# A change to a kernel

A Trainium2 kernel in raw Bass. Each change is traced through the code before it is run; then its result is given, and at the end why.

## The inputs

From the reference program:

~~~python
kernel_name = 'mk_adaln_d2_jaxref_r4_631f07'
~~~

The reference program's inputs, by name, type and shape:

~~~text
L0_attn_X: float32 [2, 2048, 256]
L0_attn_W_q: float32 [512, 256]
L0_attn_W_k: float32 [512, 256]
L0_attn_W_v: float32 [512, 256]
L0_attn_W_o: float32 [256, 512]
L0_attn_lambda_q1: float32 [16, 16]
L0_attn_lambda_k1: float32 [16, 16]
L0_attn_lambda_q2: float32 [16, 16]
L0_attn_lambda_k2: float32 [16, 16]
L0_attn_rms_scale: float32 [32]
L0_ffn_wg: float32 [256, 8]
L0_ffn_w1: float32 [8, 256, 512]
L0_ffn_w3: float32 [8, 256, 512]
L0_ffn_w2: float32 [8, 512, 256]
L0_c: float32 [2, 256]
L0_wmod: float32 [256, 1536]
L1_attn_wq: float32 [256, 256]
L1_attn_bq: float32 [256]
L1_attn_wk: float32 [256, 256]
L1_attn_bk: float32 [256]
L1_attn_wv: float32 [256, 256]
L1_attn_bv: float32 [256]
L1_attn_wo: float32 [256, 256]
L1_attn_bo: float32 [256]
L1_ffn_wg: float32 [256, 8]
L1_ffn_w1: float32 [8, 256, 1024]
L1_ffn_w2: float32 [8, 1024, 256]
L1_c: float32 [2, 256]
L1_wmod: float32 [256, 1536]
~~~

## The kernel

This version passes the check below. Parts that the changes do not touch are left out, as marked.

~~~python
from contextlib import ExitStack
import concourse.bass as bass
from concourse import mybir
F32 = mybir.dt.float32
BF16 = mybir.dt.bfloat16
I32 = mybir.dt.int32
ALU = mybir.AluOpType
ACT = mybir.ActivationFunctionType
AX = mybir.AxisListType
ds = bass.ds
P = 128
B, N, D = 2, 2048, 256
# ... lines 13 to 15 left out
GROUP = 512
# ... lines 17 to 19 left out
DV = 32
DH = 16
DQ = H * DV
# ... lines 23 to 58 left out
def wait_apart(engine, sem, value, passed):
    engine.wait_ge(sem, value)
    engine.sem_inc(passed, 1)
class Counted:
    def __init__(self, engine, sem, base=0):
        self.engine, self.sem, self.base, self.n = engine, sem, base, 0
    def then(self, instruction):
        self.n += 1
        instruction.then_inc(self.sem, 1)
        self.engine.wait_ge(self.sem, self.base + self.n)
    def then_apart(self, instruction, passed):
        self.n += 1
        instruction.then_inc(self.sem, 1)
        wait_apart(self.engine, self.sem, self.base + self.n, passed)
# ... lines 73 to 75 left out
        sb = self.sb
# ... lines 77 to 84 left out
    def sb(self, name, shape, dtype):
        return self.ctx.enter_context(self.nc.sbuf_tensor(name, shape, dtype))
# ... lines 87 to 90 left out
class stage(ExitStack):
# ... lines 92 to 94 left out
    def sb(self, n, shape, dtype):
        return self.enter_context(self.nc.sbuf_tensor(f"{self.name}_{n}", shape, dtype))
    def ps(self, n, shape, dtype=F32):
        return self.enter_context(self.nc.psum_tensor(f"{self.name}_{n}", shape, dtype))
    def sem(self, n):
        self.sems.append(self.enter_context(self.nc.semaphore(f"{self.name}_{n}")))
        return self.sems[-1]
# ... lines 102 to 104 left out
    def clear(self):
        with self.nc.Block() as block:
            @block.gpsimd
            def _(pool):
                for sem in self.sems:
                    pool.sem_clear(sem)
def setup(nc, core, X, consts, cT, wmod):
    with stage(nc, "setup") as s:
# ... lines 113 to 121 left out
        x_in, small_in, w_in, c_exp, steps, silu_ok, row_ok, row_used, pre_ok = (
            s.sem(n) for n in ("x_in", "small_in", "w_in", "c_exp_ok", "setup_steps", "silu_ok", "row_ok",
# ... lines 124 to 213 left out
def project0(nc, core, wT, qk_parts, v_rows):
    with stage(nc, "project0") as s:
# ... lines 216 to 221 left out
        SLOTS = 4
# ... lines 223 to 226 left out
        RING = 6
        ps_o = [s.ps(f"ps_o{i}", [P, GROUP]) for i in range(RING)]
        QK = 2 * DQ // P
        OUTS = QK + GT
        names = ("w_in", "steps", "var_ok", "std_ok", "normed_ok", "turned", "hT_ok",
                 "out_ok", "out_used", "hi_ok", "rest_ok", "mid_ok", "parts_ok")
        (w_in, steps, var_ok, std_ok, normed_ok, turned, hT_ok, out_ok, out_used, hi_ok,
         rest_ok, mid_ok, parts_ok) = (s.sem(n) for n in names)
        stored = [s.sem(f"stored{i}") for i in range(SLOTS)]
        v_stored = s.sem("v_stored")
# ... lines 237 to 239 left out
        def _(sp):
# ... lines 241 to 243 left out
            for slot in range(SLOTS):
                sp.sem_inc(stored[slot], 16)
            sp.sem_inc(v_stored, 16)
            for b in range(B):
                with sp.Fori(b * NG, (b + 1) * NG) as g:
                    at = sp.snap((g - b * NG) * GROUP)
                    for o in range(QK):
                        which, head = o // 4, b * H + (o % 4) * 4
                        wait_apart(sp, parts_ok, g * QK + o + 1 + SLOTS, core.passed)
# ... lines 253 to 258 left out
            for slot in range(SLOTS):
                sp.wait_ge(stored[slot], (B * NG * QK // SLOTS + 1) * 16)
        @block.scalar
        def _(act):
# ... lines 263 to 265 left out
            def step(b, g, next_b, after):
                act.wait_ge(turned, g + 1)
                act.wait_ge(out_ok, g * OUTS + 1)
# ... lines 269 to 271 left out
                for o in range(QK + 1):
                    if o < QK:
                        act.wait_ge(out_ok, g * OUTS + o + 2)
                        act.wait_ge(stored[o % SLOTS], (g * (QK // SLOTS) + o // SLOTS + 1) * 16)
                        act.activation(parts[:, o % SLOTS, 0], ps_o[o % RING][:], ACT.Copy).then_inc(hi_ok, 1)
                    if o > 0:
                        slot = (o - 1) % SLOTS
                        act.wait_ge(rest_ok, g * QK + o + 2)
                        act.activation(parts[:, slot, 1], rest[:, slot], ACT.Copy).then_inc(mid_ok, 1)
# ... lines 281 to 285 left out
        def _(pool):
            pool.sem_inc(parts_ok, SLOTS)
            def step(b, g, next_b, after):
                for o in range(QK):
                    pool.wait_ge(mid_ok, g * QK + o + 1)
                    pool.tensor_tensor(parts[:, o % SLOTS, 2], rest[:, o % SLOTS], parts[:, o % SLOTS, 1],
                                       ALU.subtract).then_inc(parts_ok, 1)
            run_ahead(pool, step)
        @block.vector
        def _(dve):
            dve.sem_inc(rest_ok, 2)
            dve.sem_inc(out_used, GT)
            def norm(g):
                chain = Counted(dve, steps, g * NORM_LINKS)
                group_norm(dve, chain, core, g, mv, stats, rstd, normed, var_ok, std_ok, None).then_inc(normed_ok, 1)
            def step(b, g, next_b, after):
                for o in range(QK):
                    dve.wait_ge(hi_ok, g * QK + o + 1)
                    dve.wait_ge(parts_ok, g * QK + o + 1)
                    dve.tensor_tensor(rest[:, o % SLOTS], ps_o[o % RING][:], parts[:, o % SLOTS, 0], ALU.subtract)\
                        .then_inc(rest_ok, 1)
                if after is not None:
                    norm(after)
                dve.wait_ge(v_stored, g * 16 + 16)
                for j in range(GT):
                    o = QK + j
                    dve.wait_ge(out_ok, g * OUTS + o + 2)
                    dve.tensor_copy(v[:, j], ps_o[o % RING][:]).then_inc(out_used, 1)
            norm(0)
            run_ahead(dve, step)
        @block.tensor
        def _(pe):
            pe.sem_inc(out_ok, 1)
            pe.wait_ge(w_in, 48)
            def turn(g):
                pe.wait_ge(normed_ok, g + 1)
                for k in range(DC):
                    for j in range(GT):
                        last = pe.transpose(ps_t[:, k, j * P:(j + 1) * P], normed[:, j, k * P:(k + 1) * P],
                                            core.c("ident"))
                last.then_inc(turned, 1)
            def step(b, g, next_b, after):
                pe.wait_ge(hT_ok, (g + 1) * DC)
                for o in range(OUTS):
                    if after is not None and o == OUTS - 2:
                        turn(after)
                    if o < 2:
                        pe.wait_ge(rest_ok, g * QK + o + 1)
                    elif o < RING:
                        pe.wait_ge(out_used, g * GT + o - 1)
                    else:
                        pe.wait_ge(rest_ok, g * QK + o - RING + 3)
                    for k in range(DC):
                        if o < QK:
                            last = pe.matmul(ps_o[o % RING][:], w[:, o // 4, k, (o % 4) * P:(o % 4 + 1) * P],
                                             hT[:, k], start=(k == 0), stop=(k == DC - 1))
                        else:
                            j = o - QK
                            last = pe.matmul(ps_o[o % RING][:], hT[:, k, j * P:(j + 1) * P], w[:, 2, k],
                                             start=(k == 0), stop=(k == DC - 1))
                    last.then_inc(out_ok, 1)
            turn(0)
            run_ahead(pe, step)
STRIPS = ((0, 0), (1, 1), (2, 0), (0, 1), (0, 2), (1, 0))
RUNS = (((0, 0, 3), (3, 0, 1), (4, 0, 2)), ((0, 0, 2), (2, 0, 3), (5, 0, 1)))
assert all([strip[which] for strip in STRIPS] == [part + n for _, part, count in RUNS[which] for n in range(count)]
           for which in range(2))
STACK = len(STRIPS) * DH
WITH_MAX = STACK + 3
HEADS = B * H
Q_TILES = N // GROUP
K_TILES = N // P
TURNS = tuple(range(Q_TILES))
STEPS = [(turn, tq, kb) for turn, tq in enumerate(TURNS) for kb in range(GT * (tq + 1))]
QUAD = 4
MAXIMA = [(a, jq, c) for a in range(2) for jq in range(K_TILES) for c in range(jq // GT + 1)]
FIRST_MAX, LAST_MAX, TURN_MAX = 2, 32, 32
def is_first(head):
    return isinstance(head, int) and head == 0
STACKS = 3
class Head:
    def __init__(self, i, n):
        self.n, self.at, self.round = STACKS * i + n, n % STACKS, i + n // STACKS
def attention0(nc, core, qk_parts, v_rows, oT, sums):
    with stage(nc, "attention0") as s:
        RING_P, RING_S, RING_M, RING_O = 2 * QUAD, 3, 3, 2
        qs = [s.sb(f"q_stack{i}", [P, 2, N], BF16) for i in range(STACKS)]
# ... lines 373 to 379 stand in the diff
        zeros = s.sb("zeros", [P, P + GROUP], BF16)
        chunk_max = s.sb("chunk_max", [P, 2, K_TILES, Q_TILES], F32)
        neg_max = s.sb("neg_max", [P, 2 * K_TILES], F32)
        max_parts = s.sb("max_parts", [2 * K_TILES, 3, P], BF16)
        max_rest = s.sb("max_rest", [2 * K_TILES, P], F32)
        ps_s = [s.ps(f"ps_s{i}", [P, GROUP]) for i in range(RING_S)]
        ps_m = [s.ps(f"ps_m{i}", [P, GROUP]) for i in range(RING_M)]
# ... lines 387 to 395 stand in the diff
        block = s.engines()
        N_STEPS, N_MAX = len(STEPS), len(MAXIMA) + 1
        LOADS = len(RUNS[0]) + len(RUNS[1]) + 1
        QUADS = N_STEPS // QUAD
        LAST = [k for k, (_, tq, kb) in enumerate(STEPS) if kb == GT * (tq + 1) - 1]
        def left(k):
            _, tq, kb = STEPS[k]
            return max(0, kb * P - tq * GROUP)
        def width(m):
            a, jq, c = MAXIMA[m]
            return min(GROUP, (jq + 1) * P - c * GROUP)
        def maxima_at(k, alone):
            if alone:
                return range(len(MAXIMA)) if k == 0 else ()
            if not FIRST_MAX <= k < LAST_MAX:
                return ()
            work = [2 * GROUP + left(m) for m in range(FIRST_MAX, LAST_MAX)]
            before, at = sum(work[:k - FIRST_MAX]), work[k - FIRST_MAX]
            return range(before * len(MAXIMA) // sum(work), (before + at) * len(MAXIMA) // sum(work))
        def ends(k, after):
            for turn, end in enumerate(LAST):
                if end + after == k:
                    return turn, False
                if end + after == k + N_STEPS:
                    return turn, True
            return None
        def run(engine, step):
            def heads(i, n, rest):
                step(*(Head(i, n + ahead) if ahead < rest else None for ahead in range(3)))
            rounds = (HEADS - 2) // STACKS - 1
            step(None, Head(0, 0), Head(0, 1))
            heads(0, 0, 3)
            with engine.Fori(0, rounds) as i:
                for n in range(1, 1 + STACKS):
                    heads(i, n, 3)
            for n in range(1 + STACKS * rounds, HEADS):
                heads(0, n, HEADS - n)
        @block.sync
        def _(sp):
            def load(to):
                nx = to.n if isinstance(to.n, int) else sp.snap(to.n)
                for which, stack in ((0, qs[to.at]), (1, ks[to.at])):
                    for strip, part, count in RUNS[which]:
                        sp.dma_start(stack[strip * DH:(strip + count) * DH].rearrange("p a t -> p (a t)"),
                                     qk_parts[part:part + count, which, ds(nx, 1)].rearrange(
                                         "s n (d a) t -> s (n d) (a t)", a=2)).then_inc(loaded[to.at], 16)
                sp.dma_start(vh[to.at][:], v_rows[:, ds(nx, 1)].rearrange("(k p) n e -> p k (n e)", p=P))\
                    .then_inc(loaded[to.at], 16)
            def step(head, after, later):
                if head is None:
                    load(after)
                if later is not None:
                    if head is not None and not is_first(head.n):
                        wait_apart(sp, score_ok, head.n * 2 * N_STEPS, core.passed)
                        wait_apart(sp, values_ok, head.n * N_STEPS, core.passed)
                    load(later)
                for turn in range(Q_TILES):
                    if head is not None and not (is_first(head.n) and turn == 0):
                        store(head.n, turn)
                if after is not None:
                    wait_apart(sp, parts_ok, after.n + 1, core.passed)
                    for part in range(3):
                        sp.dma_start(qs[after.at][STACK + part:STACK + part + 1].rearrange(
                            "p a (j t) -> p (a j) t", t=P), max_parts[:, part]).then_inc(parts_in, 16)
                else:
                    store(head.n + 1, 0)
            def store(head, turn):
                tile, slot = TURNS[turn - 1], (turn - 1) % RING_O
                h = head - 1 if turn == 0 else head
                h = h if isinstance(h, int) else sp.snap(h)
                for done, stored, to, results in ((out_ok, out_stored, oT, out[:, slot]),
                                                  (l_taken, total_stored, sums, total[0:P:DV, slot])):
                    wait_apart(sp, done, head * Q_TILES + turn + 1, core.passed)
                    sp.dma_start(to[ds(h, 1), :, tile * GROUP:(tile + 1) * GROUP].rearrange("n e t -> (n e) t"),
                                 results).then_inc(stored[slot], 16)
            for slot in range(RING_O):
                sp.sem_inc(out_stored[slot], 16)
                sp.sem_inc(total_stored[slot], 16)
            sp.sem_inc(parts_in, 48)
            run(sp, step)
            for slot in range(RING_O):
                sp.wait_ge(out_stored[slot], 16 * (1 + HEADS * Q_TILES // RING_O))
                sp.wait_ge(total_stored[slot], 16 * (1 + HEADS * Q_TILES // RING_O))
        @block.gpsimd
        def _(pool):
            def step(head, after, later):
                if head is not None:
                    for k in range(1, N_STEPS, 2):
                        pool.wait_ge(values_ok, head.n * N_STEPS + k + 1)
                        to, lo = (k - 1) % RING_P, left(k)
                        pool.tensor_tensor(probs[:, to, :, lo:], probs[:, to, :, lo:], probs[:, k % RING_P, :, lo:],
                                           ALU.add).then_inc(pair_ok, 1)
# ... lines 488 to 502 stand in the diff
                    act.wait_ge(total_stored[slot], ((head * Q_TILES + turn) // RING_O + 1) * 16)
                else:
                    act.wait_ge(total_stored[slot], (head * (Q_TILES // RING_O) + turn // RING_O + 1) * 16)
                act.wait_ge(ones_ok, head * QUADS + (LAST[turn] + 1) // QUAD + 2)
                act.activation(total[:, slot], ps_l[:], ACT.Copy).then_inc(l_taken, 1)
            def step(at_head, after, later):
                if at_head is None:
                    return
                head = at_head.n
                for k in range(N_STEPS):
                    ended = ends(k, 2)
                    if ended and not (ended[1] and is_first(head)):
                        take_values(head - 1 if ended[1] else head, ended[0])
                    ended = ends(k, QUAD + 1)
                    if ended and not (ended[1] and is_first(head)):
                        take_total(head - 1 if ended[1] else head, ended[0])
                    for a in range(2):
                        act.wait_ge(score_ok, head * 2 * N_STEPS + 2 * k + a + 1)
                        if k % QUAD == 0 and a == 0:
                            act.wait_ge(ones_ok, head * QUADS + k // QUAD + 1)
                        act.activation(probs[:, k % RING_P, a, left(k):], ps_s[(2 * k + a) % RING_S][:, left(k):],
                                       ACT.Exp, scale=float(DH) ** -0.5).then_inc(prob_ok, 1)
                if after is None:
                    take_values(head, Q_TILES - 1)
                    take_total(head, Q_TILES - 1)
            run(act, step)
        @block.vector
        def _(dve):
            for i in range(STACKS):
                dve.memset(ks[i][STACK:P], 1.0)
                dve.memset(qs[i][STACK:P], 0.0)
            dve.memset(zeros[:], 0.0)
            dve.memset(chunk_max[:], -3.0e38).then_inc(ready, 1)
            dve.sem_inc(max_used, RING_M)
            dve.sem_inc(out_ok, 1)
            dve.wait_ge(ready, 1)
            def maxima(after, items):
                for m in items:
                    a, jq, c = MAXIMA[m]
                    dve.wait_ge(max_ok, after * N_MAX + m + 1)
                    last = dve.tensor_reduce(chunk_max[:, a, jq, c:c + 1], ps_m[m % RING_M][:, 0:width(m)], AX.X,
                                             ALU.max)
                    last.then_inc(max_used, 1)
                    if m == len(MAXIMA) - 1:
                        dve.wait_ge(max_used, after * N_MAX + m + 1 + RING_M)
                        dve.tensor_reduce(neg_max[:], chunk_max[:].rearrange("p a j c -> p (a j) c"), AX.X, ALU.max,
                                          negate=True).then_inc(neg_ok, 1)
                        chain = Counted(dve, steps, after * 2)
                        m = len(MAXIMA)
                        psum = ps_m[m % RING_M][0:2 * K_TILES, 0:P]
                        dve.wait_ge(max_ok, after * N_MAX + m + 1)
                        dve.wait_ge(parts_in, (after + 1) * 48)
                        chain.then(dve.tensor_copy(max_parts[:, 0], psum))
                        dve.tensor_tensor(max_rest[:], psum, max_parts[:, 0], ALU.subtract).then_inc(max_used, 1)
                        dve.wait_ge(max_used, after * N_MAX + m + 1 + RING_M)
                        chain.then(dve.tensor_copy(max_parts[:, 1], max_rest[:]))
                        dve.tensor_tensor(max_parts[:, 2], max_rest[:], max_parts[:, 1], ALU.subtract)\
# ... lines 560 to 569 stand in the diff
                for k in range(N_STEPS):
                    ended = ends(k, 3)
                    if head is not None and ended and not (ended[1] and is_first(head)):
                        add_halves(head - 1 if ended[1] else head, ended[0])
                    if after is not None:
                        maxima(after, maxima_at(k, head is None))
                if head is not None and after is None:
                    add_halves(head, Q_TILES - 1)
            run(dve, step)
        @block.tensor
        def _(pe):
            pe.sem_inc(ones_ok, 2)
            pe.wait_ge(ready, 1)
            def score(head, at, k, a):
                _, tq, kb = STEPS[k]
                lo, n = left(k), 2 * k + a
                psum = ps_s[n % RING_S]
                if n >= RING_S:
                    pe.wait_ge(prob_ok, head * 2 * N_STEPS + n - RING_S + 1)
                elif not is_first(head):
                    pe.wait_ge(prob_ok, head * 2 * N_STEPS - (n == 0))
                diagonal = kb * P >= tq * GROUP
                last = pe.matmul(psum[:, lo:], ks[at][0:WITH_MAX, a, kb * P:(kb + 1) * P],
                                 qs[at][0:WITH_MAX, a, tq * GROUP + lo:(tq + 1) * GROUP], start=True,
                                 stop=not diagonal)
                if diagonal:
                    last = pe.matmul(psum[:, lo:lo + P], core.ident_bf[:], core.mask_k_bf[:], start=False, stop=True)
                last.then_inc(score_ok, 1)
            def clear(psum):
                pe.matmul(psum[:], zeros[:, 0:P], zeros[:, P:], start=True, stop=False)
            def values(head, at, k):
# ... lines 601 to 607 stand in the diff
                    for a in range(2):
                        strip, lo = (n * 2 + a) * DV, left(k + n)
                        last = pe.matmul(ps_o[strip:strip + DV, lo:], vh[at][:, kb + n],
                                         probs[:, (k + n) % RING_P, a, lo:], start=tq > 0 and kb == 0,
                                         stop=kb == GT * (tq + 1) - 2, tile_position=(0, strip))
                last.then_inc(values_ok, 2)
            def ones(head, quad):
                turn, tq, kb = STEPS[quad * QUAD]
                pe.wait_ge(pair_ok, head * (N_STEPS // 2) + (quad + 1) * (QUAD // 2))
                if kb == 0:
                    pe.wait_ge(l_taken, head * Q_TILES + turn + 1)
                    if tq == 0:
                        clear(ps_l)
                for pair in range(QUAD // 2):
                    k = quad * QUAD + 2 * pair
                    for a in range(2):
                        strip = (2 * pair + a) * DV
                        last = pe.matmul(ps_l[strip:strip + DV, left(k):], core.c("ones")[:, 0:DV],
                                         probs[:, k % RING_P, a, left(k):], start=tq > 0 and kb == 0,
                                         stop=kb == GT * tq, tile_position=(0, strip))
                last.then_inc(ones_ok, 1)
            def maxima(after, at, items):
                for m in items:
                    a, jq, c = MAXIMA[m]
                    w = width(m)
                    diagonal = c == jq // GT
                    pe.wait_ge(max_used, after * N_MAX + m + 1)
                    last = pe.matmul(ps_m[m % RING_M][:, 0:w], qs[at][0:STACK, a, jq * P:(jq + 1) * P],
                                     ks[at][0:STACK, a, c * GROUP:c * GROUP + w], start=True, stop=not diagonal)
                    if diagonal:
                        last = pe.matmul(ps_m[m % RING_M][:, w - P:w], core.ident_bf[:], core.mask_q_bf[:],
                                         start=False, stop=True)
                    last.then_inc(max_ok, 1)
            def turn_maxima(after):
                m = len(MAXIMA)
                pe.wait_ge(neg_ok, after + 1)
                pe.wait_ge(max_used, after * N_MAX + m + 1)
                pe.transpose(ps_m[m % RING_M][0:2 * K_TILES, 0:P], neg_max[:], core.c("ident")).then_inc(max_ok, 1)
            def step(at_head, next_head, later):
                if at_head is None:
                    pe.wait_ge(loaded[0], LOADS * 16)
                    maxima(0, 0, range(len(MAXIMA)))
                    turn_maxima(0)
                    return
                head, at = at_head.n, at_head.at
                after, other = (None, None) if next_head is None else (next_head.n, next_head.at)
                if is_first(head):
                    pe.wait_ge(parts_in, (head + 2) * 48)
                    for n in range(RING_S):
                        score(head, at, n // 2, n % 2)
                score(head, at, 1, 1)
                for k in range(0, N_STEPS, 2):
                    items = [] if after is None else [*maxima_at(k, False), *maxima_at(k + 1, False)]
                    if after is not None and k == FIRST_MAX:
                        pe.wait_ge(loaded[other], (next_head.round + 1) * (LOADS * 16))
                    more = k + 2 < N_STEPS
                    if more:
                        score(head, at, k + 2, 0)
                        score(head, at, k + 2, 1)
                    third = -(-len(items) // 3)
                    maxima(after, other, items[:third])
                    if more:
                        score(head, at, k + 3, 0)
                    elif after is not None:
                        pe.wait_ge(parts_in, (after + 2) * 48)
                        score(after, other, 0, 0)
                    values(head, at, k)
                    if not more and after is not None:
                        score(after, other, 0, 1)
                        score(after, other, 1, 0)
                    maxima(after, other, items[third:2 * third])
                    if more:
                        score(head, at, k + 3, 1)
                    maxima(after, other, items[2 * third:])
                    if k >= QUAD and k % QUAD == 0:
                        ones(head, k // QUAD - 1)
                    elif k == 0 and not is_first(head):
                        ones(head - 1, QUADS - 1)
                    if after is not None and k == TURN_MAX:
                        turn_maxima(after)
# ... lines 688 to 690 left out
def attention0_out(nc, core, oT, sums, lambdas, rms_scale, woT):
    with stage(nc, "out0") as s:
# ... lines 693 to 700 left out
        two = s.sb("two", [P, GT, H, 2, DV], F32)
        o = [s.sb(f"o{i}", [P, GT, H, DV], F32) for i in range(2)]
        gate = s.sb("gate", [P, B * NG // 2, D], F32)
        square = s.sb("square", [P, GT, H, DV], F32)
# ... lines 705 to 707 left out
        ps_h = [s.ps(f"ps_h{i}", [P, H, 2, DV]) for i in range(2)]
# ... lines 709 to 713 left out
        (w_in, lam_prod, lam_exp, lam_ok, w_ok, recip_ok, steps, l_steps, turned_l, turned_h, two_ok, sub_ok, square_ok,
         mean_ok, root_ok, o_ok, turned_o, oT_ok, y_ok, x_ok) = (s.sem(n) for n in names)
        loaded = [s.sem(f"loaded{i}") for i in range(2)]
# ... lines 717 to 727 left out
        def _(sp):
# ... lines 729 to 732 left out
            for strip in range(P // DV):
                sp.dma_start(scale[strip * DV:(strip + 1) * DV], rms_scale.rearrange("(d a) -> d a", a=1))\
# ... lines 735 to 749 left out
        def _(act):
            act.wait_ge(lam_prod, 1)
            act.activation(lam_two[:], lam_two[:], ACT.Exp).then_inc(lam_exp, 1)
            def step(now, after, at, pair):
# ... lines 754 to 757 left out
                for j in range(GT):
                    act.wait_ge(y_ok, now * GT + j + 1)
                    act.wait_ge(turned_o, now * GT + j + 1)
                    act.activation(oT_sb[:, j % 2], ps_t[:], ACT.Copy).then_inc(oT_ok, 1)
# ... lines 762 to 775 left out
        def _(dve):
# ... lines 777 to 794 left out
            def norm(now, at):
                dve.wait_ge(steps, (now + 1) * GT)
                dve.tensor_scalar(mean[at][:], mean[at][:], 1.0 / DV, LN_EPS, ALU.mult, ALU.add).then_inc(mean_ok, 1)
# ... lines 798 to 800 left out
                for j in range(GT):
                    dve.tensor_tensor(o[at][:, j], o[at][:, j], mean[at][:, j].unsqueeze(2)
                                      .broadcast_to([P, H, DV]), ALU.mult).then_inc(o_ok, 1)
# ... lines 804 to 810 left out
            def normalise(after, j):
                dve.wait_ge(turned_h, after * GT + j + 2 + GT)
                dve.tensor_tensor(two[:, j].rearrange("p h a d -> p (h a) d"),
                                  ps_h[j % 2][:].rearrange("p h a d -> p (h a) d"),
                                  recip[:, j].rearrange("p h a -> p (h a)").unsqueeze(2)
                                  .broadcast_to([P, 2 * H, DV]), ALU.mult).then_inc(two_ok, 1)
# ... lines 817 to 840 left out
        def _(pe):
# ... lines 842 to 850 left out
            def turn(after, place, j):
# ... lines 852 to 862 left out
            def step(now, after, at, pair):
                if after is not None:
                    turn_totals(after, 1 - at, pair + at)
                    turn(after, 1 - at, 0)
                    turn(after, 1 - at, 1)
                if now is not None:
                    turn_back(now, 0, at)
                for j in range(GT):
                    if after is not None and j + 2 < GT:
                        turn(after, 1 - at, j + 2)
# ... lines 873 to 883 left out
def gates(nc, core, layer, wg, h_rows, scores):
    with stage(nc, f"gates{layer}") as s:
# ... lines 886 to 897 left out
        (w_in, steps, var_ok, std_ok, h_ok, turned, hT_ok, logits_ok, soft, exp_ok,
         scores_out) = (s.sem(n) for n in names)
        stored = [s.sem(f"stored{i}") for i in range(2)]
# ... lines 901 to 927 left out
        def _(act):
# ... lines 929 to 932 left out
            def copy(g, at):
                act.wait_ge(logits_ok, g + 1)
                act.wait_ge(turned, g + 3)
                act.activation(hT[:], ps_t[at][:], ACT.Copy).then_inc(hT_ok, 1)
# ... lines 937 to 1008 left out
def listing0(nc, core, place, slots):
    chunks = CAP0 // P
    with stage(nc, "list0") as s:
# ... lines 1012 to 1022 left out
        steps, marks_ok, zero_ok, low_ok, low_used, done = (s.sem(n) for n in (
# ... lines 1024 to 1068 left out
def route0(nc, core, scores, place):
    TOP_BIT = 29
    ROUNDS = (TOP_BIT + 1) // 2
    with stage(nc, "route0") as s:
# ... lines 1073 to 1076 left out
        add = s.sb("add", [P, NE], I32)
# ... lines 1078 to 1089 left out
        steps, count_ok, total_ok, mask_ok, sums_ok = (s.sem(n) for n in (
# ... lines 1091 to 1165 left out
def experts0(nc, core, h_rows, slots, w1, w3, w2, added):
# ... lines 1167 to 1170 left out
    with stage(nc, "experts0") as s:
# ... lines 1172 to 1186 left out
        names = ("zero_ok", "zero_out", "index_ok", "score_ok", "scaled_ok", "turned", "xT_ok", "up_ok",
                 "silu_ok", "hid_ok", "down_ok", "out_ok", "out_free", "scattered")
        (zero_ok, zero_out, index_ok, score_ok, scaled_ok, turned, xT_ok, up_ok, silu_ok, hid_ok, down_ok,
         out_ok, out_free, scattered) = (s.sem(n) for n in names)
        w_in = [s.sem(f"w_in{i}") for i in range(2)]
        gathered = [s.sem(f"gathered{i}") for i in range(2)]
# ... lines 1193 to 1211 left out
        def _(pool):
            pool.sem_inc(out_free, 2)
            def step(now, after):
# ... lines 1215 to 1227 left out
                if now is not None:
                    wait_apart(pool, out_ok, (now.u + 2) * 2, core.passed)
# ... lines 1230 to 1238 left out
        def _(act):
            act.sem_inc(out_ok, 2)
            def step(now, after):
# ... lines 1242 to 1245 left out
                if after is not None:
                    act.wait_ge(turned, after.u + 2)
                    act.activation(xT[after.part][:], ps_t[:], ACT.Copy).then_inc(xT_ok, 1)
                if now is not None:
                    act.wait_ge(out_free, now.u + 1)
                    for n in range(2):
                        act.wait_ge(down_ok, now.u * 2 + n + 1)
                        act.activation(out[now.part][:, 2 * n:2 * n + 2], ps_y[n][:], ACT.Copy).then_inc(out_ok, 1)
# ... lines 1254 to 1276 left out
        def _(pe):
            pe.sem_inc(turned, 1)
            def step(now, after):
# ... lines 1280 to 1297 left out
                if now is not None:
                    pe.wait_ge(hid_ok, (now.u + 1) * MC + 2)
                    for n in range(2):
                        pe.wait_ge(out_ok, now.u * 2 + n + 1)
# ... lines 1302 to 1307 left out
def project1(nc, core, added, wq, wk, wv, bq, bk, bv, qT, kT, v):
    with stage(nc, "project1") as s:
# ... lines 1310 to 1321 left out
        QK = 2 * DC
        VO = GT // 2
        ps_o = [s.ps(f"ps_o{i}", [P, GROUP]) for i in range(QK + VO)]
        names = ("w_in", "steps", "var_ok", "std_ok", "gated_ok", "normed_ok", "turned", "hT_ok", "out_ok",
                 "split_ok", "exp_ok", "sum_ok", "v_ok")
        (w_in, steps, var_ok, std_ok, gated_ok, normed_ok, turned, hT_ok, out_ok, split_ok, exp_ok, sum_ok,
         v_ok) = (s.sem(n) for n in names)
        extra_in = s.sem("extra_in")
# ... lines 1330 to 1347 left out
        def _(act):
# ... lines 1349 to 1351 left out
            def modulate(b, g):
                act.wait_ge(turned, g + 1)
                act.wait_ge(out_ok, g * (QK + VO) + 1)
# ... lines 1355 to 1378 left out
        def _(dve):
# ... lines 1380 to 1391 left out
            def step(b, g, next_b, after):
                for o in range(QK):
                    dve.wait_ge(out_ok, g * (QK + VO) + o + 2)
                    dve.wait_ge(sum_ok, g * QK + o + 1)
                    column = bias[:, o // DC, o % DC:o % DC + 1]
                    dve.tensor_scalar(low[:, o], ps_o[o][:], column, 0.0, ALU.add, ALU.min)
                    dve.tensor_scalar(high[:, o], ps_o[o][:], column, 0.0, ALU.add, ALU.max).then_inc(split_ok, 1)
                    if o == 0 and after is not None:
                        norm(next_b, after)
                for n in range(VO):
                    dve.wait_ge(out_ok, g * (QK + VO) + QK + n + 2)
                    dve.tensor_tensor(v[:, ds(g * GT + 2 * n, 2), :],
                                      ps_o[QK + n][:].rearrange("p (j d) -> p j d", j=2),
# ... lines 1405 to 1408 left out
        def _(pe):
            pe.sem_inc(out_ok, 1)
            pe.wait_ge(w_in, 6 * 16)
            def turn(g):
# ... lines 1413 to 1418 left out
            def step(b, g, next_b, after):
                pe.wait_ge(hT_ok, (g + 1) * DC)
                for o in range(QK):
                    pe.wait_ge(split_ok, g * QK + o + 1)
                    for k in range(DC):
                        last = pe.matmul(ps_o[o][:], w[:, o // DC, k, (o % DC) * P:(o % DC + 1) * P], hT[:, k],
                                         start=(k == 0), stop=(k == DC - 1))
                    last.then_inc(out_ok, 1)
                for n in range(VO):
                    if after is not None and n == VO - 1:
                        turn(after)
                    pe.wait_ge(v_ok, g * VO + n + 1)
                    for j in range(2):
                        for k in range(DC):
                            t = 2 * n + j
                            last = pe.matmul(ps_o[QK + n][:, j * D:(j + 1) * D], hT[:, k, t * P:(t + 1) * P],
                                             w[:, 2, k], start=(k == 0), stop=(k == DC - 1))
                    last.then_inc(out_ok, 1)
            turn(0)
            run_ahead(pe, step)
def linear1(nc, core, wo, bo, qT, kT, v):
# ... lines 1440 to 1442 left out
    with stage(nc, "linear1") as s:
# ... lines 1444 to 1461 left out
        ps_o = ps_tok[:, 0:DC * P // 32].rearrange("p (k n) e -> p k (n e)", k=DC)
        ps_x = s.ps("ps_x", [P, 2, D])
        names = ("w_in", "ready", "copied", "q_ok", "a_ok", "masked_ok", "k_turned", "k_ok", "out_ok", "outT_ok",
                 "state_in", "state_ok", "turned", "den_ok", "o_ok", "o_turned", "oT_ok", "y_ok", "y_sum", "y_done",
                 "x_ok")
        (w_in, ready, copied, q_ok, a_ok, masked_ok, k_turned, k_ok, out_ok, outT_ok, state_in, state_ok, turned,
         den_ok, o_ok, o_turned, oT_ok, y_ok, y_sum, y_done, x_ok) = (s.sem(n) for n in names)
# ... lines 1469 to 1505 left out
        def _(act):
            def step(b, old, now, new, newer, at):
                if now is not None:
                    act.wait_ge(turned, now + 1)
                    act.wait_ge(out_ok, now + 1)
                    act.activation(outT[:], ps_out[:], ACT.Copy).then_inc(outT_ok, 1)
                if old is not None:
                    act.wait_ge(y_ok, old + 1)
                    act.wait_ge(o_turned, old + 1)
                    act.activation(oT[:], ps_o, ACT.Copy).then_inc(oT_ok, 1)
                if new is not None:
                    act.wait_ge(k_turned, new + 1)
                    act.activation(k_tok[1 - at][:], ps_x[:, 0].rearrange("p (g t) -> p g t", g=HG), ACT.Copy)\
# ... lines 1519 to 1521 left out
        def _(dve):
# ... lines 1523 to 1527 left out
            def first(b):
                if b > 0:
                    dve.wait_ge(out_ok, b * CHUNKS)
# ... lines 1531 to 1566 left out
        def _(pe):
# ... lines 1568 to 1576 left out
            def step(b, old, now, new, newer, at):
# ... lines 1578 to 1585 left out
                if now is not None:
# ... lines 1587 to 1597 left out
                    last.then_inc(out_ok, 1)
# ... lines 1599 to 1604 left out
                if old is not None:
                    pe.wait_ge(o_ok, old + 1)
                    for k in range(DC):
                        last = pe.transpose(ps_o[:, k], o[:, 8 * k:8 * k + 8].rearrange("p h e -> p (h e)"),
# ... lines 1609 to 1632 left out
def route1(nc, core, scores, source, weight):
    with stage(nc, "route1") as s:
# ... lines 1635 to 1642 left out
        steps, mask_ok, sums_ok = (s.sem(n) for n in ("steps", "mask_ok", "sums_ok"))
# ... lines 1644 to 1675 left out
def listing1(nc, core, source, slots):
    COLS = NE * CAP1 // P
    PART = T // 4
    with stage(nc, "list1") as s:
# ... lines 1680 to 1689 left out
        steps, marks_ok, low_ok, done = (s.sem(n) for n in ("steps", "marks_ok", "low_ok", "done"))
# ... lines 1691 to 1722 left out
def experts1(nc, core, h_rows, slots, w1, w2, outputs):
    CH = CAP1 // P
    MC = HID1 // P
    RING = 4
    with stage(nc, "experts1") as s:
# ... lines 1728 to 1738 left out
        names = ("zero_ok", "zero_out", "index_ok", "turned", "xT_ok", "up_ok", "hid_ok", "relu_ok", "down_ok",
                 "out_ok")
        (zero_ok, zero_out, index_ok, turned, xT_ok, up_ok, hid_ok, relu_ok, down_ok, out_ok) = (
            s.sem(n) for n in names)
        w_in = [s.sem(f"w_in{i}") for i in range(2)]
        gathered = [s.sem(f"gathered{i}") for i in range(2)]
        stored = [s.sem(f"stored{i}") for i in range(2)]
        block = s.engines()
        @block.sync
        def _(sp):
# ... lines 1749 to 1759 left out
            def store(e, at):
                start = e * CAP1 if isinstance(e, int) else sp.snap(e * CAP1)
                wait_apart(sp, out_ok, e * 2 + 4, core.passed)
# ... lines 1763 to 1788 left out
        def _(act):
            act.sem_inc(out_ok, 2)
            def step(now, after):
# ... lines 1792 to 1795 left out
                if after is not None:
                    act.wait_ge(turned, after.u + 3)
                    act.activation(xT[after.at][:], ps_t[:], ACT.Copy).then_inc(xT_ok, 1)
                if now is not None:
                    act.wait_ge(stored[now.at], now.pair * 16 + 16)
                    for n in range(2):
                        act.wait_ge(down_ok, now.u * 2 + n + 1)
                        act.activation(out[now.at][:, 2 * n:2 * n + 2], ps_y[n][:], ACT.Copy).then_inc(out_ok, 1)
# ... lines 1804 to 1813 left out
        def _(pe):
            pe.sem_inc(turned, 2)
            def step(now, after):
# ... lines 1817 to 1833 left out
                if now is not None:
                    pe.wait_ge(hid_ok, (now.u + 1) * (MC // 2))
                    pe.wait_ge(relu_ok, (now.u + 1) * (MC // 2))
                    for n in range(2):
                        pe.wait_ge(out_ok, now.u * 2 + n + 1)
# ... lines 1839 to 1844 left out
def finish(nc, core, outputs, source, weight, result):
    HALF = 4
    RING = 2 * HALF
    with stage(nc, "finish") as s:
# ... lines 1849 to 1851 left out
        index_ok, gated_ok, x_ok, out = (s.sem(n) for n in ("index_ok", "gated_ok", "x_ok", "out"))
        gathered = [s.sem(f"gathered{i}") for i in range(RING)]
# ... lines 1854 to 1895 left out
def program(nc, X, consts, cT0, wmod0, cT1, wmod1, wq0, wk0, wv0, wo0, lq1, lk1, lq2, lk2, rms_scale, wg0, e_w1,
            e_w3, e_w2, wq1, bq1, wk1, bk1, wv1, bv1, wo1, bo1, wg1, f_w1, f_w2, result):
    qk_parts = nc.dram_tensor("qk_parts", (3, 2, HEADS, DV, N), BF16, kind="Internal").ap()
    v_rows = nc.dram_tensor("v_rows", (N, HEADS, DV), F32, kind="Internal").ap()
    oT = nc.dram_tensor("heads_out", (HEADS, 2 * DV, N), F32, kind="Internal").ap()
# ... lines 1901 to 1962 left out
~~~

## The check

Each version is built for the chip and then run in the instruction-level simulator with its race detector on. The run must end, and the outputs must be finite and agree with the reference within bounds. A version can fail by a data race, a semaphore race, a deadlock, NaN or inf, wrong values, a read of memory that it has not written, or a refusal by the build. The simulator fills memory that was never written with NaN and refuses most reads of bytes that still belong to an earlier tile. The race detector takes semaphore waits and drains, with what follows from them, as order. Queue order serves between TensorE's matmuls and transposes, except in the row-tile case below; on another engine it does not order a compute instruction's write after an earlier compute instruction's read, whatever the distance. It also counts as data races, when nothing orders them, two engines on one PSUM bank and 32-partition quadrant, reads included; two matmuls from different row tiles of one tiling mode into one bank and quadrant; and two Pool instructions in which different Q7 cores both read or both write the same 16 partitions, the cores being counted from each operand's start partition. A wait on an engine's compute instruction covers its earlier compute instructions. Most reads of SBUF or PSUM bytes last written under another tensor's name are refused, padding included.

## Change 1, to the kernel above

~~~diff
--- before.py
+++ after.py
@@ -373,7 +373,6 @@
         ks = [s.sb(f"k_stack{i}", [P, 2, N], BF16) for i in range(STACKS)]
         vh = [s.sb(f"v_head{i}", [P, K_TILES, DV], F32) for i in range(STACKS)]
         probs = s.sb("probs", [P, RING_P, 2, GROUP], F32)
-        even = s.sb("even_sb", [2 * DV, RING_O, GROUP], F32)
         odd = s.sb("odd_sb", [2 * DV, RING_O, GROUP], F32)
         out = s.sb("out_sb", [2 * DV, RING_O, GROUP], F32)
         total = s.sb("total_sb", [P, RING_O, GROUP], F32)
@@ -387,9 +386,9 @@
         ps_o = s.ps("ps_o", [P, GROUP])
         ps_l = s.ps("ps_l", [P, GROUP])
         names = ("ready", "score_ok", "prob_ok", "values_ok", "pair_ok", "ones_ok", "max_ok", "max_used", "steps",
-                 "neg_ok", "parts_ok", "parts_in", "o_taken", "l_taken", "out_ok")
+                 "neg_ok", "parts_ok", "parts_in", "odd_ok", "l_taken", "out_ok")
         (ready, score_ok, prob_ok, values_ok, pair_ok, ones_ok, max_ok, max_used, steps, neg_ok, parts_ok,
-         parts_in, o_taken, l_taken, out_ok) = (s.sem(n) for n in names)
+         parts_in, odd_ok, l_taken, out_ok) = (s.sem(n) for n in names)
         loaded = [s.sem(f"loaded{i}") for i in range(STACKS)]
         out_stored = [s.sem(f"out_stored{i}") for i in range(RING_O)]
         total_stored = [s.sem(f"total_stored{i}") for i in range(RING_O)]
@@ -488,15 +487,13 @@
             run(pool, step)
         @block.scalar
         def _(act):
-            act.sem_inc(o_taken, 1)
             act.sem_inc(l_taken, 1)
             def take_values(head, turn):
                 slot = turn % RING_O
                 if not (is_first(head) and turn < RING_O):
                     act.wait_ge(out_ok, head * Q_TILES + turn)
                 act.wait_ge(values_ok, head * N_STEPS + LAST[turn] + 1)
-                act.activation(odd[:, slot], ps_o[2 * DV:], ACT.Copy)
-                act.activation(even[:, slot], ps_o[0:2 * DV], ACT.Copy).then_inc(o_taken, 1)
+                act.activation(odd[:, slot], ps_o[2 * DV:], ACT.Copy).then_inc(odd_ok, 1)
             def take_total(head, turn):
                 slot = turn % RING_O
                 if isinstance(head, int):
@@ -560,10 +557,10 @@
                             .then_inc(parts_ok, 1)
             def add_halves(head, turn):
                 slot = turn % RING_O
-                dve.wait_ge(o_taken, head * Q_TILES + turn + 2)
+                dve.wait_ge(odd_ok, head * Q_TILES + turn + 1)
                 dve.wait_ge(out_stored[slot], (head * Q_TILES // RING_O + turn // RING_O + 1) * 16
                             if isinstance(head, int) else (head * (Q_TILES // RING_O) + turn // RING_O + 1) * 16)
-                dve.tensor_tensor(out[:, slot], even[:, slot], odd[:, slot], ALU.add).then_inc(out_ok, 1)
+                dve.tensor_tensor(out[:, slot], ps_o[0:2 * DV], odd[:, slot], ALU.add).then_inc(out_ok, 1)
             def step(at_head, next_head, later):
                 head = None if at_head is None else at_head.n
                 after = None if next_head is None else next_head.n
@@ -601,7 +598,7 @@
                 turn, tq, kb = STEPS[k]
                 pe.wait_ge(prob_ok, head * 2 * N_STEPS + 2 * k + 4)
                 if kb == 0:
-                    pe.wait_ge(o_taken, head * Q_TILES + turn + 1)
+                    pe.wait_ge(out_ok, head * Q_TILES + turn + 1)
                     if tq == 0:
                         clear(ps_o)
                 for n in range(2):
~~~

### Trace

1. The hunks in order.
 - Hunk 1 drops the SBUF tensor `even_sb`, so space only falls.
 - Hunk 2 renames the semaphore `o_taken` to `odd_ok`; the count of names stays 15.
 - Hunk 3 (ACT) drops `act.sem_inc(o_taken, 1)` and the copy of `ps_o[0:2 * DV]`. The copy of `ps_o[2 * DV:]` to `odd` now posts `odd_ok`.
 - Hunk 4 (DVE) makes `add_halves` wait `odd_ok >= head*4+turn+1` and read `ps_o[0:2 * DV]` itself.
 - Hunk 5 (PE) makes `values` at `kb == 0` wait on `out_ok` instead of `o_taken`.

2. Operands of the new add. `ps_o[0:64]` is one PSUM input, `odd[:, slot]` an SBUF input on partitions 0 to 63, and `out` is in SBUF. The Trainium skill (PSUM) allows a VectorE instruction at most one tensor input from PSUM, which holds here. The engine is `dve`, not `pool`, and the shapes are [64, 512] throughout. The operands are legal.

3. Semaphore counts. `odd_ok` starts at 0 and gains 1 per turn, so the result of turn 0 of head 0 needs 1, which is its own copy. For head 3 turn 2 it needs 15, and 12 + 3 copies give exactly that. The lost initial increment is matched by the +2 becoming +1. `out_ok` starts at 1 through `dve.sem_inc(out_ok, 1)`. At head 0 turn 0, PE needs 1, which is met before any add. At head 0 turn 1 it needs 2, one add; at head 1 turn 0 it needs 5, four adds. The counts name the right add.

4. Bank order on `ps_o`. Could DVE's read meet ACT's read or PE's write? ACT reads quadrants 2 and 3, DVE quadrants 0 and 1, and DVE waits `odd_ok`. ACT waits `values_ok >= head*40+LAST[turn]+1` before copying, so DVE's read follows PE's writes through it. PE's next write follows `out_ok`, posted by the add, which itself waited for ACT's copy. The old guarantee is kept by this chain, so no conflict arises while the waits can be met.

5. Slot reuse of `odd`. ACT waits `out_ok >= head*4+turn`; at turn 2 of head 0 that is 2, so the add of turn 0 is done. The slot is free in time.

6. The new wait moves the release of `ps_o` from ACT to DVE. Question: can DVE reach the add while PE stands at the new wait? The lengths of the turns are 4, 8, 12 and 16, so `N_STEPS` is 40 and `LAST = [3, 11, 23, 39]`. ACT's copy stood at `ends(k, 2)`, which is k = 5 for turn 0. DVE's add stands at `ends(k, 3)`, k = 6 for turn 0. DVE's loop for each k runs the add and then `maxima(after, maxima_at(k, head is None))`. So before the add at k = 6, DVE's program holds the maxima of k = 2 to 5 for the following head. Each waits `max_ok >= after * N_MAX + m + 1`, which PE posts.

7. Which maxima fall there. `MAXIMA` has 2 * 4 * (1+2+3+4) = 80 entries, and `N_MAX` is 81. The work is 1024 + `left(m)` for m = 2 to 31. The left terms are 256 + 384 at k = 2, 3, then 768 for the diagonals of turns 1 and 2 each, giving 30720 + 2176 = 32896. Work before k = 4 is 1280 + 1408 = 2688; before k = 5 it is 3712; before k = 6 it is 4736. Times 80 over 32896 these floor to 6, 9 and 11. So `maxima_at(4)` is m = 6, 7, 8 and `maxima_at(5)` is m = 9, 10.

8. PE in head 0 (`after` = 1), k = 4. `items` is [6, 7, 8, 9, 10] and `third` is 2. The queue is `score` 6a, 6b, maxima 6 and 7, `score` 7a, `values(head, at, 4)`, and only then maxima 8 and 9, `score` 7b, maximum 10. Step 4 of `STEPS` is (1, 1, 0): `kb == 0`, turn 1. The call therefore executes `pe.wait_ge(out_ok, 0*4 + 1 + 1)`, which is 2.

9. Does PE get as far as that wait? `score` 7a has n = 14 and needs `prob_ok` 12, the activations of k = 0 to 5. ACT at k = 4 waits `ones_ok >= 2`, given by `pe.sem_inc(ones_ok, 2)`. ACT at k = 5 runs `take_values(0, 0)`, which needs `values_ok` 4, posted by `values` at k = 2. So ACT posts `odd_ok` 1 and `prob_ok` 12, and PE arrives at `out_ok >= 2`.

10. DVE at the same time. `out_ok` holds 1. DVE in head 0 at k = 4 reduces m = 6 and 7 (`max_ok` 81 + 8 = 89 is posted), then waits for m = 8: `max_ok >= 1*81 + 8 + 1 = 90`. The matmul for m = 8 is behind `values(4)` in PE's stream. The add that would raise `out_ok` to 2 is behind m = 8, 9 and 10 in DVE's stream. Each engine waits on the other.

11. Can any other increment break this? `out_ok` has two printed sources, the initial `dve.sem_inc` and the add. `max_ok` is posted only by PE's maxima and `turn_maxima`. Neither engine can skip a wait in its own stream. In the earlier form PE waited on `o_taken`, posted by ACT at k = 5, and ACT does not depend on maxima, so no cycle stood there. The cycle is new, and it does not depend on timing.

12. Does it also close elsewhere? At turn 2, PE's `values(12)` needs the add at DVE k = 14, behind the maxima of k = 12 and 13, part of which follow `values(12)` too. At k = 24 the same holds. The first head stops the run before these matter.

13. Weighing. Operands, counts, bank order and slot reuse all close. The cycle of steps 8 to 10 is met on every schedule, in the first attention head, before any output of this stage is written. The forecast is a hang with PE at `out_ok >= 2` and DVE at `max_ok >= 90`.

Verdict before the run: it deadlocks (chance of passing: 3 in 100).

### Result

The version deadlocked.

~~~text
DeadlockException: Deadlock detected!
simulate(): machine quiescent with 47 timeline(s) still parked — deadlock:
  core 0 I-1615: parked on SemWait { wait: SyncWait { sync_type: semaphore, id: 142, ant_name: Some("attention0_out_ok"), wait_mode: sem_ge_imm, wait_value: Some(2), wait_reg: None }, receive_overhead_ns: 0 }
  core 0 I-2110: parked on SemWait { wait: SyncWait { sync_type: semaphore, id: 131, ant_name: Some("attention0_values_ok"), wait_mode: sem_ge_imm, wait_value: Some(6), wait_reg: None }, receive_overhead_ns: 35 }
  core 0 I-2604: parked on SemWait { wait: SyncWait { sync_type: semaphore, id: 129, ant_name: Some("attention0_score_ok"), wait_mode: sem_ge_imm, wait_value: Some(16), wait_reg: None }, receive_overhead_ns: 8 }
[cut]
~~~

## Trying a fix

Steps 8 to 10 found it: PE parks at `out_ok` 2 in `values(4)`. Pool's `values_ok` 6 and ACT's `score_ok` 16 (score 7b) lie behind that wait. The add must precede DVE's k = 4 maxima; moving `max_ok` matmuls would disturb PE's interleaving.

~~~diff
--- before.py
+++ after.py
@@ -566,5 +566,5 @@
                 after = None if next_head is None else next_head.n
                 for k in range(N_STEPS):
-                    ended = ends(k, 3)
+                    ended = ends(k, 1)
                     if head is not None and ended and not (ended[1] and is_first(head)):
                         add_halves(head - 1 if ended[1] else head, ended[0])
~~~

The adds now stand at k = 4, 12, 24 and the next head's 0, before every maximum that PE issues behind the waiting `values`. `odd_ok` comes from ACT one step later, which needs only scores, values and maxima of earlier pairs. The store of two turns before needs `l_taken` from ACT at k = 8, 16, 28 or 4, always earlier than the add. Counts and space stay unchanged; a missed dependency or race on `ps_o` is the remaining risk. Chance of passing: 90 in 100.

The patched version passed the check.

The pass confirms that moving the add breaks the cycle; the patched version was not run on a chip. It cures the fault; the add, with its wait for ACT's copy, now stands before the maxima of k = 4 in DVE's stream. "The add must precede DVE's k = 4 maxima" is false: it need only precede m = 8. The printed `out_ok` 2 is likely SP's in `store`. "Needs only scores, values and maxima" omits `ones_ok`, the `total_stored` waits in `take_total` and the `out_ok` wait for slot reuse.

## Why change 1 failed

An engine issues its stream in order, so a wait can never be met if its increment stands behind something that needs, directly or through other engines, what the waiting engine posts only after that wait. This follows from the code's waits. Before the change ACT's copies released `ps_o`, and turn 0's copy stood behind no later maximum. A chip would hang too: the Trainium skill (Debugging Trainium Hangs) lists unsatisfiable semaphore waits as a hang cause.

The trace in hindsight. The forecast was right, by the true cause. Steps 8 to 10 decided it. The message did not show DVE's `max_ok` 90, which is recounted from the code.

Step 11, "ACT does not depend on maxima", is false as a general statement. For turn 0 of head 0, whose `out_ok` wait is skipped, it holds of the maxima behind `values(4)`, but `take_values` at turn 2 waits `out_ok` 2, which the add at DVE k = 6 posts behind m = 0 to 10. The finding is not affected.

Step 12's later cycles recount as true; the patched version places those adds before the maxima concerned.

To carry over. When the release of a buffer moves to another engine, list what that engine's program holds before the releasing instruction, and check that none of it needs, directly or through other engines, something that the waiting engine posts only after its new wait.
